# A change to a kernel

A Trainium2 kernel in raw Bass. Each change is traced through the code before it is run; then its result is given, and at the end why.

## The inputs

From the reference program:

~~~python
kernel_name = 'mk_seq_postln_d1_jaxref_r4_dfec09'
_drawn_inputs = setup_inputs
def setup_inputs(seed: int=0):
    np.random.seed(seed)
    _w = jnp.asarray
    def _L0_attn_setup():
        import jax, jax.numpy as jnp
        import numpy as np
        B, T, C = (4, 512, 256)
        NUM_HEADS = 16
        OUT_DIM = 256
        HEAD_DIM = OUT_DIM // NUM_HEADS
        key = jax.random.key(seed)
        kx, kk, kq, kv, kp = jax.random.split(key, 5)
        return {'x': jax.random.normal(kx, (B, T, C), dtype=jnp.float32), 'W_key': jax.random.normal(kk, (OUT_DIM, C), dtype=jnp.float32), 'W_query': jax.random.normal(kq, (OUT_DIM, C), dtype=jnp.float32), 'W_value': jax.random.normal(kv, (OUT_DIM, C), dtype=jnp.float32), 'W_proj': jax.random.normal(kp, (OUT_DIM, OUT_DIM), dtype=jnp.float32)}
    _L0_attn_in = _L0_attn_setup()
    def _L0_ffn_setup():
        import jax, jax.numpy as jnp
        import numpy as np
        DIM = 256
        NUM_EXPERTS = 8
        HIDDEN = 1024
        CAP_FACTOR = 2.0
        B, S = (4, 512)
        key = jax.random.key(seed)
        ks = jax.random.split(key, 6)
        scale_r = 1.0 / np.sqrt(DIM)
        scale_1 = 1.0 / np.sqrt(DIM)
        scale_2 = 1.0 / np.sqrt(HIDDEN)
        return {'x': jax.random.normal(ks[0], (B, S, DIM), dtype=jnp.float32), 'router_w': jax.random.uniform(ks[1], (NUM_EXPERTS, DIM), jnp.float32, -scale_r, scale_r), 'w1': jax.random.uniform(ks[2], (NUM_EXPERTS, DIM, HIDDEN), jnp.float32, -scale_1, scale_1), 'b1': jax.random.uniform(ks[3], (NUM_EXPERTS, HIDDEN), jnp.float32, -scale_1, scale_1), 'w2': jax.random.uniform(ks[4], (NUM_EXPERTS, HIDDEN, DIM), jnp.float32, -scale_2, scale_2), 'b2': jax.random.uniform(ks[5], (NUM_EXPERTS, DIM), jnp.float32, -scale_2, scale_2)}
    _L0_ffn_in = _L0_ffn_setup()
    _d = {'L0_attn_x': _L0_attn_in['x'], 'L0_attn_W_key': _L0_attn_in['W_key'], 'L0_attn_W_query': _L0_attn_in['W_query'], 'L0_attn_W_value': _L0_attn_in['W_value'], 'L0_attn_W_proj': _L0_attn_in['W_proj'], 'L0_ffn_router_w': _L0_ffn_in['router_w'], 'L0_ffn_w1': _L0_ffn_in['w1'], 'L0_ffn_b1': _L0_ffn_in['b1'], 'L0_ffn_w2': _L0_ffn_in['w2'], 'L0_ffn_b2': _L0_ffn_in['b2']}
    _x0 = _d['L0_attn_x']
    _d['L0_attn_x'] = jax.random.normal(jax.random.fold_in(jax.random.key(seed), 1), (8, 512, 256), dtype=_x0.dtype)
    del _x0
    return _d
def setup_inputs(seed=0):
    import zlib
    import numpy as np
    out = dict(_drawn_inputs(seed))
    spreads = {}
    factors = {'L0_ffn_b1': 8.0, 'L0_ffn_b2': 8.0}
    for name, (base, spread) in spreads.items():
        noise = np.random.default_rng([zlib.crc32(name.encode()), seed]).standard_normal(out[name].shape)
        drawn = base * np.exp(spread * noise) if base else spread * noise
        out[name] = jnp.asarray(drawn.astype(out[name].dtype))
    for name, factor in factors.items():
        out[name] = (out[name] * factor).astype(out[name].dtype)
    return out
~~~

## The kernel

This version passes the check below. Parts that the changes do not touch are left out, as marked.

~~~python
import numpy as np
import concourse.bass as bass
from concourse import mybir
from contextlib import ExitStack
F32 = mybir.dt.float32
F32R = mybir.dt.float32r
BF16 = mybir.dt.bfloat16
I32 = mybir.dt.int32
U32 = mybir.dt.uint32
ALU = mybir.AluOpType
ACT = mybir.ActivationFunctionType
AX = mybir.AxisListType
P = 128
B, T, C = 8, 512, 256
H, D = 16, 16
E, HID = 8, 1024
CAP = int(T * 2.0 / E) + 1
KC = C // P
TT = T // P
KH = HID // P
PAIRS = H // 2
GROUPS = H // 4
VW = 32
BIG_NEG = -1.0e30
EPS = 1e-5
S_SCALE = float(C) ** -1 * float(D) ** -0.5
O_SCALE = float(C) ** -0.5 * float(C) ** -0.5
K_PARTS = (0, 0, 1, 1, 0, 2)
Q_PARTS = (0, 1, 0, 1, 2, 0)
BLOCKS = len(K_PARTS) + len(Q_PARTS)
KQ = len(K_PARTS) * D
KM = KQ + 3
ST_UNITS = (((0, 0, 0),), ((0, 1, 0), (0, 3, 384)), ((0, 2, 0), (1, 2, 256)), ((1, 0, 0),), ((1, 1, 0), (1, 3, 384)))
UP = len(ST_UNITS)
ST_AT = {(h, kb): (u, c) for u, unit in enumerate(ST_UNITS) for h, kb, c in unit}
N_UNITS = [(qb, h - heads + 1, heads) for h in range(H) for qb, heads in ((3, 1), (2, 1), (1, 2), (0, 4)) if (h + 1) % heads == 0]
NU = len(N_UNITS)
N_QUARTER = NU // 4
ST_RING, N_RING, PT_RING = 2, 3, 4
STAGES = (
# ... lines 41 to 75 left out
SECOND_AT = (
# ... lines 77 to 83 left out
NAT_LEAD = 3
HH = H // 2
HALF = T // 2
B_AT = 64
EARLY = 6
ROUNDS = -(-CAP // 8)
PIECES = 4
CUT_AT = [(B - 1, 12 + 3 * piece) for piece in range(2 * PIECES)]
NEXT_CUT_AT, NEXT_LOW_AT = ((B, 1), (B, 12)), (B, 11)
PICK_AT = ((B - 2, 33), (B - 2, 35), (B, 3))
ROUND_AT = [(B - 1, place) for place in (11, 12, 14, 15, 17, 18, 20, 21, 23, 24, 26, 27, 29, 31, 33, 35, 37)]
STARTED = [(-2, stage, n) for stage in ("qk", "v", "stack") for n in range(4)]
STARTED += [(-1, stage, n) for stage in ("qk", "v") for n in range(4)]
STARTED += [(-1, "stack", 0), (-1, "nmcut", 0), (-1, "nm", 0)]
AV_PLACES = (4, 5, 6, 7)
BY_ACT = ("qk", "v", "nm", "ot")
BY_DVE = ("onorm", "proj", "pick", "picked")
def steps():
    for i in range(-3, B + 1):
        for g in range(4):
            nat_b, nat_0 = (4 * i + g + NAT_LEAD) // 4, (4 * i + g + NAT_LEAD) % 4 * N_QUARTER
            for k in range(10):
# ... lines 106 to 123 left out
                for gg, kk, stage, ahead, n in STAGES:
                    if (gg, kk) == (g, k) and 0 <= i + ahead < B and (i, stage, n) not in STARTED:
                        yield stage, i + ahead, n
                for gg, kk, stage, n in SECOND_AT:
# ... lines 128 to 146 left out
                if (i, place) == PICK_AT[2]:
                    yield "picked", 0, 0
                    yield "joined", 0, 0
                    yield "fetch", 0, 0
def numbers(stages):
    return {x: n for n, x in enumerate(x for x in steps() if x[0] in stages)}
def pick_round(nc, link, pool, best, at, r):
    src, eight = pool[r % 2], slice(8 * r, 8 * r + 8)
    link(nc.vector.max(best[:, eight], src[:, :]))
    link(nc.vector.max_index(at[:, eight], best[:, eight], src[:, :]))
    if r + 1 < ROUNDS:
        link(nc.vector.match_replace(pool[(r + 1) % 2][:, :], best[:, eight], src[:, :], -1.0))
def take_halves(nc, halves, scores, seqs):
    n = (seqs.stop - seqs.start) * E
    for half in range(2):
        yield nc.vector.tensor_copy(halves[:, :, half * B_AT:half * B_AT + n],
                                    scores[:, 2 * half:2 * half + 2, seqs, :].rearrange("p t b e -> p t (b e)"))
def put_halves(nc, ps, halves, n, ident):
    for t in range(2):
        ins = nc.tensor.transpose(ps[0:B_AT + n, t * P:(t + 1) * P], halves[:, t, 0:B_AT + n], ident[:, :])
    return ins
def turn_halves(nc, ps, best_f, best, n, ident):
    rows = B_AT + n
    for row, first, last, at in ((P, 0, 1, 0), (1, P, 0, 4 * n + B_AT)):
        for x, begin, col in ((best_f, first, 0), (best, first, n), (best, last, 3 * n), (best_f, last, 2 * n)):
            ins = nc.tensor.transpose(ps[0:row, at + col:at + col + rows], x[:, begin:begin + row], ident[0:rows, 0:rows])
    return ins
def piece_of(part, name, piece):
    if name == "w1":
        return part[:, piece * KC // PIECES, (piece % 2) * HID // 2:(piece % 2 + 1) * HID // 2]
    return part[:, piece * KH // PIECES:(piece + 1) * KH // PIECES, :]
def weight_parts(ahead, name, slot):
    m, n = (KC, HID) if name == "w1" else (KH, C)
    both = ahead[name][:, slot, :].bitcast(F32R).rearrange("p (i m n) -> p i m n", i=2, m=m)
    return both[:, 0, :, :], both[:, 1, :, :]
def attention(nc, block, both, ctx, xt_d, x_d, wqkv_d, wp_d, wpn_d, rw_d, x1_d, acc_d, ident, mirror, halves, scores, chosen, w1_d, w2_d, b1_d, ahead):
    def sb(name, shape, dt):
        return ctx.enter_context(nc.sbuf_tensor(name, shape, dt))
    def pb(name, shape, dt=F32):
        return ctx.enter_context(nc.psum_tensor(name, shape, dt))
    def sem(name):
        return both.enter_context(nc.semaphore(name))
# ... lines 189 to 293 left out
    part_d = nc.dram_tensor("part_d", [2, 2, 3, 2, P, T], BF16).ap()
# ... lines 295 to 297 left out
    def is_first(stage, b):
        return stage in ("qk", "v") and b == 0
    def stage_bank(stage, b, n):
        return st_ps[act_no[(stage, b, n)] % ST_RING] if is_first(stage, b) else stage_ps[turn_no[(stage, b, n)] % 2]
# ... lines 302 to 304 left out
        def store_rows(b):
            sp.wait_ge(x1_ready, TT * (b + 1))
            for dst in (x1_d, acc_d):
                sp.dma_start(dst[b * T:(b + 1) * T, :].rearrange("(t p) n -> p t n", p=P), res[:, b % 2, :, :]).then_inc(x1_out, 16)
        seen["store_rows"] = store_rows
        def load_xt(b):
            sp.dma_start(xt[:, :, :], xt_d[:, b * T:(b + 1) * T].rearrange("(k p) n -> p k n", p=P)).then_inc(xt_in, 16)
# ... lines 312 to 314 left out
        for stage, b, n in steps():
# ... lines 316 to 364 left out
    def _(pool):
        made = [0]
        def link(ins):
            made[0] += 1
            ins.then_inc(pool_step, 1)
            pool.wait_ge(pool_step, made[0])
# ... lines 371 to 385 left out
        for stage, b, n in steps():
# ... lines 387 to 421 left out
            elif stage == "cut" and b == 0:
# ... lines 423 to 426 left out
                nc.gpsimd.tensor_tensor(piece_of(lo, name, piece), piece_of(raw, name, piece),
                                        piece_of(hi, name, piece).bitcast(F32), ALU.subtract).then_inc(cut, 1)
            elif stage == "fetch":
                pool.wait_ge(dve_free, dve_no[("picked", 0, 0)] + 1)
                pool.wait_ge(x1_out, 32 * EARLY)
# ... lines 432 to 437 left out
        def finish_row(b, n):
            act.wait_ge(rstd_ready, b + 1)
            row = res[:, b % 2, n, :]
            nc.scalar.activation(row, row, ACT.Identity, bias=shift[:, n:n + 1], scale=rstd[:, n:n + 1]).then_inc(x1_ready, 1)
        def exponentials(b):
            act.wait_ge(lg_ready, b + 1)
            if b >= 1:
                act.wait_ge(scored, b)
            nc.scalar.activation(lge[:, :, :], lg[:, :, :], ACT.Exp).then_inc(lexp, 1)
        seen.update(finish_row=finish_row, exponentials=exponentials)
        for stage, b, n in steps():
# ... lines 449 to 520 left out
        def link(ins):
            made[0] += 1
            ins.then_inc(dve_step, 1)
            dve.wait_ge(dve_step, made[0])
# ... lines 525 to 528 left out
        def logits(b):
            u = scores[:, :, b, :]
            dve.wait_ge(dve_free, dve_no[("proj", b, TT - 1)] + 1)
            link(nc.vector.tensor_reduce(out=lmax[:, :], in_=u, axis=AX.X, op=ALU.max))
            if b >= 1:
                dve.wait_ge(lexp, b)
            link(nc.vector.tensor_tensor(lg[:, :, :], u, lmax[:, :].unsqueeze(2).to_broadcast([P, TT, E]), ALU.subtract))
            dve.wait_ge(rstd_ready, b + 1)
            nc.vector.tensor_tensor(lg[:, :, :], lg[:, :, :], rstd[:, :].unsqueeze(2).to_broadcast([P, TT, E]), ALU.mult).then_inc(lg_ready, 1)
        def shares(b):
            dve.wait_ge(lexp, b + 1)
            link(nc.vector.tensor_reduce(out=lsum[:, :], in_=lge[:, :, :], axis=AX.X, op=ALU.add))
            link(nc.vector.reciprocal(linv[:, :], lsum[:, :]))
            nc.vector.tensor_tensor(scores[:, :, b, :], lge[:, :, :], linv[:, :].unsqueeze(2).to_broadcast([P, TT, E]), ALU.mult).then_inc(scored, 1)
        seen.update(logits=logits, shares=shares)
        for stage, b, n in steps():
# ... lines 545 to 666 left out
        for stage, b, n in steps():
# ... lines 668 to 732 left out
                which, half_ = n % 2, n // 2
                pe.wait_ge(x_hi, b + 1)
                cols = slice(which * C + half_ * P, which * C + half_ * P + P)
                for at, (w, x) in enumerate(((w_hi, xt_hi), (w_lo, xt_hi), (w_hi, xt_lo))):
                    if at == 2:
                        pe.wait_ge(x_split, b + 1)
                    for k in range(KC):
                        ins = nc.tensor.matmul(ps[:, :], w[:, k, cols], x[:, k, :], start=at + k == 0, stop=at == 2 and k == KC - 1)
                ins.then_inc(act_ready, 1)
            elif stage == "v":
                if b == 0 and n == 0:
                    pe.wait_ge(rw_split, 1)
                toks = slice(n * P, (n + 1) * P)
                for at, (w, x) in enumerate(((w_hi, xt_hi), (w_hi, xt_lo), (w_lo, xt_hi))):
                    for k in range(KC):
                        ins = nc.tensor.matmul(ps[:, 0:C + E], x[:, k, toks], w[:, k, 2 * C:3 * C + E],
                                               start=at + k == 0, stop=at == 2 and k == KC - 1)
                ins.then_inc(act_ready, 1)
            elif stage == "centre":
                pe.wait_ge(rw_mean, 1)
                pe.wait_ge(rw_in, 16)
                for k in range(KC):
                    ins = nc.tensor.matmul(av_ps[:, 0:E], mean_of[:, :], rw[:, k, :], start=k == 0, stop=k == KC - 1)
                ins.then_inc(rw_mean, 1)
            elif stage == "fold":
                pe.wait_ge(wpn_in, 16)
                pe.wait_ge(rw_split, 1)
                for m in range(KC):
                    for k in range(KC):
                        ins = nc.tensor.matmul(av_ps[:, m * E:(m + 1) * E], wpn[:, k, m * P:(m + 1) * P], rw[:, k, :],
                                               start=k == 0, stop=k == KC - 1)
                ins.then_inc(rw_fold, 1)
            elif stage == "nm":
                pe.wait_ge(nm_parts, 2 * b + n + 1)
                for t in range(TT):
                    ins = nc.tensor.transpose(ps[:, :].bitcast(BF16)[0:3 * HH, t * P:(t + 1) * P], nm3[:, t, :, :].rearrange("p i h -> p (i h)"), ident_b[:, :])
                ins.then_inc(act_ready, 1)
            elif stage == "ot":
                pe.wait_ge(dve_free, dve_no[("onorm", b, 3)] + 1)
                for t in range(TT):
                    ins = nc.tensor.transpose(ps[:, t * P:(t + 1) * P], o_nat[:, t, n * P:(n + 1) * P], ident[:, :])
                ins.then_inc(act_ready, 1)
            elif stage == "proj":
                if b == 0 and n == 0:
                    pe.wait_ge(wp_in, 16)
                    pe.wait_ge(wp_ready, 1)
                pe.wait_ge(act_free, act_no[("ot", b, 1)] + 1)
                toks = slice(n * P, (n + 1) * P)
                for k in range(KC):
                    ins = nc.tensor.matmul(ps[:, 0:C + E], o_t[:, k, toks], wp[:, k, :], start=k == 0, stop=k == KC - 1)
                ins.then_inc(dve_ready, 1)
            elif stage == "pick":
                pe.wait_ge(scored, EARLY)
                pe.wait_ge(halved, 2)
                put_halves(nc, ps, halves, early, ident).then_inc(dve_ready, 1)
            elif stage == "picked":
                pe.wait_ge(best_ready, 1)
                turn_halves(nc, ps, best_f, best, early, ident).then_inc(dve_ready, 1)
            elif stage == "joined":
                pe.wait_ge(sides_in, 2)
                pe.wait_ge(bases, 3)
                nc.tensor.matmul(stage_bank("picked", b, n)[:, 0:2 * early], mirror[:, :], sides[:, 2 * early + B_AT:],
                                 start=True, stop=True).then_inc(mirrored, 1)
    return seen
LEFT = B
CHUNKS = ((0, 1, 2), (3, 4, 5), (6, 7, LEFT))
NC = len(CHUNKS)
LATE = B - EARLY
JOBS = [(0, 0), (0, 1), (1, 0), (1, 1), (0, 2), (1, 2)] + [(e, c) for e in range(2, E - 1) for c in range(NC)]
JOBS += [(E - 1, c) for c in (2, 0, 1)]
NQ = len(JOBS)
H_RING, Y_RING, TOK_RING, G_RING = 3, 2, 3, 3
TURN_AT, FETCH_AT = 6, 5
LO_BY_POOL = 2
PICKED_AT, JOINED_AT = (2, 1), (2, 2)
ROWS_AT, LAST_ROWS_AT = (-1, 3), (0, 1)
ROUNDS_IN = (3, 8, 6)
DOWN_AT = (2, 5, 8)
SHORT_DOWN_AT = (0, 1, 3)
def reach(tile):
    return EARLY * T if tile < EARLY else B * T
def rows_of(tile):
    return B if tile == LEFT else P
def job(q):
    e, c = JOBS[q]
    return e, CHUNKS[c], sum(rows_of(j) for j in CHUNKS[c])
FIRST_JOB = {e: min(q for q in range(NQ) if JOBS[q][0] == e) for e in range(E)}
LAST_JOB = {e: max(q for q in range(NQ) if JOBS[q][0] == e) for e in range(E)}
ON_CHIP = CHUNKS[JOBS[NQ - 1][1]]
FINISH = [((NQ - 2, 0), "load", 6), ((NQ - 2, 1), "load", 7), ((NQ - 2, 2), "norm", 6), ((NQ - 2, 4), "norm", 7)]
FINISH += [((NQ - 2, 8), "load", b) for b in (0, 1, 2) + ON_CHIP]
FINISH += [((NQ - 2, 8), "norm", 0), ((NQ - 2, 9), "norm", 1), ((NQ - 1, 4), "norm", 2)]
ON_CHIP_AT = [((NQ - 3, 1), "place", 0)] + [((NQ - 2, 2 + 2 * n), "spot", b) for n, b in enumerate(ON_CHIP)]
ON_CHIP_AT += [((NQ - 1, 7), "spread", ON_CHIP[0]), ((NQ - 1, 7), "norm", ON_CHIP[0])]
ON_CHIP_AT += [((NQ - 1, 8), stage, b) for b in ON_CHIP[1:] for stage in ("spread", "norm")]
NORMS = [b for _, stage, b in FINISH + ON_CHIP_AT if stage == "norm"]
FIN_NO = {b: n for n, b in enumerate(NORMS)}
FIN_OWN = 4
def low_at(stage, e, piece):
    if e == 1:
        return -1, 4 + piece
    q, m = cut_at("cut1" if stage == "low1" else "cut2", e)
    m += (2 if stage == "low1" else 3) + piece
    return q + m // (KH + 2), m % (KH + 2)
def cut_at(stage, e):
    if stage == "cut1":
        return FIRST_JOB[e] - 2, 1
    return max(FIRST_JOB[e] - 2, LAST_JOB[e - 2] + 1 if e >= 2 else 0), 4
def expert_steps():
    rounds = 0
    yield "turn", 0, 0
    yield "lastlog", 0, 0
    for q in range(-1, NQ):
        for m in range(KH + 2):
            if q + 1 < NQ and m < KH:
                yield "up", q + 1, m
            if (q, m) == ROWS_AT:
                yield "rows", 0, 0
            if (q, m) == LAST_ROWS_AT:
                yield "lastrows", 0, 0
            for e in range(2, E):
                for stage in ("cut1", "cut2"):
                    if (q, m) == cut_at(stage, e):
                        yield stage, e, 0
            if q + 1 < len(ROUNDS_IN) and (m + 1) * ROUNDS_IN[q + 1] // (KH + 1) > m * ROUNDS_IN[q + 1] // (KH + 1):
                yield "round", 0, rounds
                rounds += 1
            for at, stage, b in FINISH:
                if (q, m) == at:
                    yield stage, b, 0
            if (q, m) == PICKED_AT:
                yield "picked", 0, 0
            if (q, m) == JOINED_AT:
                yield "joined", 0, 0
            if m == (1 if q < 0 else TURN_AT + 2 if q + 2 == LAST_JOB[0] else TURN_AT) and q + 2 < NQ:
                yield "turn", q + 2, 0
            if m == FETCH_AT and TOK_RING <= q + 3 < NQ:
                yield "fetch", q + 3, 0
            down_at = SHORT_DOWN_AT if q == NQ - 2 else DOWN_AT
            if q >= 0 and m in down_at:
                yield "down", q, down_at.index(m)
            for at, stage, b in ON_CHIP_AT:
                if (q, m) == at:
                    yield stage, b, 0
            for e in range(1, E):
                for stage in ("low1", "low2") if e > 1 else ("low2",):
                    for piece in range(PIECES):
                        if (q, m) == low_at(stage, e, piece):
                            yield stage, e, piece
def adds_before():
    out = {}
    for q, (e, c) in enumerate(JOBS):
        for j in CHUNKS[c]:
            out[q, j] = {}
            for x in range(B + 1) if j == LEFT else (j, LEFT):
                adders = [JOBS[qq][0] for qq in range(q) if x in CHUNKS[JOBS[qq][1]]]
                out[q, j][x] = max([n + 1 for n, adder in enumerate(adders) if adder != e], default=0)
    return out
ADDS = adds_before()
def experts(nc, block, both, ctx, seen, x1_d, acc_d, w1_d, w2_d, b2_d, out_d, ident, mirror, halves, scores, chosen, ahead):
    def sb(name, shape, dt):
        return ctx.enter_context(nc.sbuf_tensor(name, shape, dt))
    def sem(name):
        return both.enter_context(nc.semaphore(name))
    late = LATE * E
    tok_no, gate, left_f, left_gate = (chosen[n] for n in ("tok_no", "gate", "left_f", "left_gate"))
    both_halves = B_AT + late
    row_pool = [sb(f"late_pool{n}", [both_halves, HALF], F32) for n in range(2)]
    best = sb("late_best", [both_halves, 8 * ROUNDS], F32)
    best_at = sb("late_best_at", [both_halves, 8 * ROUNDS], U32)
    best_f = sb("late_best_f", [both_halves, 8 * ROUNDS], F32)
    sides = sb("late_sides", [P, 4 * late + B_AT], F32)
    ends = sb("late_ends", [1, 4 * late + B_AT], F32)
    first_side = sb("late_first_side", [P, late], F32)
    no = sb("late_no", [P, late], F32)
    end_gate = sb("late_end_gate", [1, late], F32)
    end_side = sb("late_end_side", [1, late], F32)
    end_no = sb("late_end_no", [1, late], F32)
    base_i = sb("late_base_i", [P, LATE, E], I32)
    lbase_i = sb("lbase_i", [B, E], I32)
    left_no = sb("left_no", [B, E], U32)
    b1 = ahead["b1"]
    b2 = sb("b2", [P, E, C], F32)
    w1_raw, w2_raw = ahead["w1_raw"], ahead["w2_raw"]
    w1_hi, w1_lo = zip(*(weight_parts(ahead, "w1", slot) for slot in range(2)))
    w2_hi, w2_lo = zip(*(weight_parts(ahead, "w2", slot) for slot in range(2)))
    tok = [ahead["tok0"], ahead["tok1"]] + [sb(f"tok{n}", [P, 3, C], F32) for n in range(2, TOK_RING)]
    tt_hi = sb("tt_hi", [P, TOK_RING, KC, 3 * P], F32R)
    tt_lo = sb("tt_lo", [P, TOK_RING, KC, 3 * P], F32R)
    g = sb("g", [P, G_RING, 3 * P], F32)
    h_hi = sb("h_hi", [P, 2, KH, 3 * P], F32R)
    h_lo = sb("h_lo", [P, 2, KH, 3 * P], F32R)
    y = sb("y", [P, B + 1, C], F32)
    fin_own = sb("fin", [P, FIN_OWN, TT, C], F32)
    fin = [fin_own[:, n, :, :] for n in range(FIN_OWN)]
    for raw in (w1_raw[:, :, :].rearrange("p k n -> p (k n)"), w2_raw[:, :, :].rearrange("p m n -> p (m n)")):
        fin += [raw[:, n * TT * C:(n + 1) * TT * C].rearrange("p (t n) -> p t n", t=TT) for n in range(2)]
    stats2 = sb("stats2", [P, TT, 6], F32)
    mv2 = sb("mv2", [P, B, TT, 2], F32)
    ve2 = sb("ve2", [P, B, TT], F32)
    nmean = sb("nmean", [P, B, TT], F32)
    half2 = sb("half2", [P, TT], F32)
    rstd2 = sb("rstd2", [P, B, TT], F32)
    shift2 = sb("shift2", [P, B, TT], F32)
    place = sb("place", [P, T], F32)
    spot_no = sb("spot_no", [P, len(ON_CHIP)], F32)
    spots = [buf[:, :, :].rearrange("p a c -> p (a c)")[:, 0:T] for buf in tok]
    tp_ps = [ctx.enter_context(nc.psum_tensor(f"tp_ps{n}", [P, T], F32)) for n in range(KC)]
    h_ps = [ctx.enter_context(nc.psum_tensor(f"h_ps{n}", [P, T], F32)) for n in range(H_RING)]
    y_ps = [ctx.enter_context(nc.psum_tensor(f"y_ps{n}", [P, T], F32)) for n in range(Y_RING)]
    pick_ps = ctx.enter_context(nc.psum_tensor("pick_ps", [P, T], F32))
# ... lines 944 to 959 left out
    w1_cut, w2_cut = ahead["w1_cut"], ahead["w2_cut"]
    tok_in = [ahead["tok_in0"], ahead["tok_in1"]] + [sem(f"tok_in{n}") for n in range(2, TOK_RING)]
    tp_done = sem("tp_done")
    tp_hi = sem("tp_hi")
    tp_lo = sem("tp_lo")
    h_done = sem("h_done")
    g_done = sem("g_done")
    g_hi, g_lo = sem("g_hi"), sem("g_lo")
    y_done = sem("y_done")
    y_out = sem("y_out")
    y_ready = sem("y_ready")
    added = [sem(f"added{n}") for n in range(B + 1)]
    fin_in = [sem(f"fin_in{n}") for n in range(B)]
    fin_step = sem("fin_step")
    fin_var, fin_rstd, fin_done = sem("fin_var"), sem("fin_rstd"), sem("fin_done")
    fin_out = sem("fin_out")
    placed, spotted = sem("placed"), sem("spotted")
    spread_done, spread_in = sem("spread_done"), sem("spread_in")
    @block.sync
    def _(sp):
        def load_w1(e):
            sp.wait_ge(w1_cut, PIECES * e)
            sp.dma_start(w1_raw[:, :, :], w1_d[e].rearrange("(k p) n -> p k n", p=P)).then_inc(w1_in, 16)
        def load_w2(e):
            sp.wait_ge(w2_cut, PIECES * e)
            sp.dma_start(w2_raw[:, :, :], w2_d[e].rearrange("(k p) n -> p k n", p=P)).then_inc(w2_in, 16)
        sp.dma_start(b2[:, :, :], b2_d.rearrange("e c -> (e c)").rearrange("(o n) -> o n", o=1).to_broadcast([P, E * C])).then_inc(b2_in, 16)
        load_w1(2)
        for stage, q, n in expert_steps():
            if stage == "lastrows":
                seen["store_rows"](B - 1)
            elif stage == "low1" and n == PIECES - 1 and q + 1 < E:
                load_w1(q + 1)
            elif stage == "low2" and n == PIECES - 1 and q + 1 < E:
                load_w2(q + 1)
            elif stage == "load":
                at = FIN_NO[q]
                sp.wait_ge(added[q], 16 * (E - 1 if q in ON_CHIP else E))
                sp.wait_ge(added[LEFT], 16 * E)
                if at >= FIN_OWN:
                    sp.wait_ge(w1_cut, PIECES * E)
                    sp.wait_ge(w2_cut, PIECES * E)
                sp.dma_start(fin[at], acc_d[q * T:(q + 1) * T, :].rearrange("(t p) n -> p t n", p=P)).then_inc(fin_in[at], 16)
            elif stage == "joined":
                sp.wait_ge(left_out, 2)
                sp.dma_start(left_f[EARLY:B, :], end_no[:, :]).then_inc(left_in, 16)
                sp.dma_start(left_gate[EARLY:B, :], end_gate[:, :]).then_inc(left_in, 16)
        for half in range(2):
            rows = slice(half * TT // 2, (half + 1) * TT // 2)
            sp.wait_ge(fin_done, TT * (B - 1) + (half + 1) * TT // 2)
            sp.dma_start(out_d[NORMS[-1] * T:(NORMS[-1] + 1) * T, :].rearrange("(t p) n -> p t n", p=P)[:, rows, :],
                         fin[B - 1][:, rows, :]).then_inc(fin_out, 16)
        sp.wait_ge(fin_out, 16 * (B + 1))
    @block.gpsimd
    def _(pool):
        def choice(e, j):
            return left_no[:, e:e + 1] if j == LEFT else tok_no[:, j, e:e + 1]
        def gather(q):
            e, tiles, _ = job(q)
            if q >= TOK_RING:
                pool.wait_ge(tp_done, KC * (q - TOK_RING + 1))
            if LEFT in tiles:
                pool.wait_ge(picked, 2)
                pool.wait_ge(seen["x1_out"], 32 * B)
            for at, j in enumerate(tiles):
                nc.gpsimd.indirect_dma_start(tok[q % TOK_RING][0:rows_of(j), at, :], None, x1_d[0:reach(j), :],
                                             bass.IndirectOffsetOnAxis(ap=choice(e, j), axis=0)).then_inc(tok_in[q % TOK_RING], 16)
        nc.gpsimd.iota(base_i[:, :, :], pattern=[[T, LATE], [0, E]], base=EARLY * T + HALF, channel_multiplier=0).then_inc(bases, 1)
        nc.gpsimd.iota(lbase_i[:, :], pattern=[[0, E]], base=0, channel_multiplier=T).then_inc(bases, 1)
        nc.gpsimd.memset(half2[:, :], -0.5).then_inc(bases, 1)
        pool.wait_ge(seen["dve_free"], seen["dve_last"])
        gather(2)
        for stage, q, n in expert_steps():
            if stage == "fetch":
                gather(q)
            elif stage == "up" and q < LO_BY_POOL:
                _, _, cols = job(q)
                at = KH * q + n
                if q >= 2 and n == 0:
                    pool.wait_ge(y_done, 3 * (q - 1))
                pool.wait_ge(g_hi, at + 1)
                nc.gpsimd.tensor_tensor(h_lo[:, q % 2, n, 0:cols], g[:, at % G_RING, 0:cols],
                                        h_hi[:, q % 2, n, 0:cols].bitcast(F32), ALU.subtract).then_inc(g_lo, 1)
            elif stage == "place":
                nc.gpsimd.iota(place[:, :].bitcast(I32), pattern=[[1, T]], base=0, channel_multiplier=0).then_inc(placed, 1)
            elif stage == "down" and q < NQ - 1:
                e, tiles, _ = job(q)
                j = tiles[n]
                pool.wait_ge(y_ready, 3 * q + n + 1)
                for other, count in ADDS[q, j].items():
                    if count:
                        pool.wait_ge(added[other], 16 * count)
                nc.gpsimd.indirect_dma_start(acc_d[0:reach(j), :], bass.IndirectOffsetOnAxis(ap=choice(e, j), axis=0),
                                             y[0:rows_of(j), j, :], None, compute_op=ALU.add).then_inc(added[j], 16)
            elif stage == "norm":
                at = FIN_NO[q]
                pool.wait_ge(bases, 3)
                pool.wait_ge(fin_var, 2 * (at + 1))
                nc.gpsimd.tensor_tensor(rstd2[:, at, :], ve2[:, at, :], half2[:, :], ALU.pow).then_inc(fin_rstd, 1)
                pool.wait_ge(fin_rstd, 2 * at + 1)
                nc.gpsimd.tensor_tensor(shift2[:, at, :], nmean[:, at, :], rstd2[:, at, :], ALU.mult).then_inc(fin_rstd, 1)
    @block.scalar
    def _(act):
        for stage, q, n in expert_steps():
            if stage == "turn":
                _, _, cols = job(q)
                for k in range(KC):
                    act.wait_ge(tp_done, KC * q + k + 1)
                    if q >= TOK_RING:
                        act.wait_ge(h_done, KH * (q - TOK_RING + 1))
                    nc.scalar.activation(tt_hi[:, q % TOK_RING, k, 0:cols], tp_ps[k][:, 0:cols], ACT.Copy).then_inc(tp_hi, 1)
            elif stage == "up":
                e, _, cols = job(q)
                at = KH * q + n
                if at == 0:
                    act.wait_ge(ahead["b1_in"], 16)
                act.wait_ge(h_done, at + 1)
                if at >= G_RING:
                    act.wait_ge(g_lo, at - G_RING + 1)
                nc.scalar.activation(g[:, at % G_RING, 0:cols], h_ps[at % H_RING][:, 0:cols], ACT.Gelu,
                                     bias=b1[:, e, n:n + 1]).then_inc(g_done, 1)
                if q >= 2 and n == 0:
                    act.wait_ge(y_done, 3 * (q - 1))
                act.wait_ge(g_done, at + 1)
                nc.scalar.activation(h_hi[:, q % 2, n, 0:cols], g[:, at % G_RING, 0:cols], ACT.Copy).then_inc(g_hi, 1)
            elif stage in ("cut1", "cut2"):
                raw, hi, came, done = (w1_raw, w1_hi, w1_in, w1_top) if stage == "cut1" else (w2_raw, w2_hi, w2_in, w2_top)
                if q >= 2 and stage == "cut1":
                    act.wait_ge(h_done, KH * (LAST_JOB[q - 2] + 1))
                elif q >= 2:
                    act.wait_ge(y_done, 3 * (LAST_JOB[q - 2] + 1))
                act.wait_ge(came, 16 * (q + 1))
                nc.scalar.activation(hi[q % 2], raw[:, :, :], ACT.Copy).then_inc(done, PIECES)
            elif stage == "lastlog":
                seen["exponentials"](B - 1)
            elif stage == "lastrows":
                for t in range(TT):
                    seen["finish_row"](B - 1, t)
        def store(b, at):
            act.wait_ge(fin_done, TT * (at + 1))
            act.dma_start(out_d[b * T:(b + 1) * T, :].rearrange("(t p) n -> p t n", p=P), fin[at]).then_inc(fin_out, 16)
        for b, at in FIN_NO.items():
            act.wait_ge(fin_rstd, 2 * (at + 1))
            for t in range(TT):
                row = fin[at][:, t, :]
                total = spread_ps[-1][t // 2][:, t % 2 * C:(t % 2 + 1) * C] if b == ON_CHIP[-1] else row
                nc.scalar.activation(row, total, ACT.Identity, bias=shift2[:, at, t:t + 1], scale=rstd2[:, at, t:t + 1]).then_inc(fin_done, 1)
            if at:
                store(NORMS[at - 1], at - 1)
    @block.vector
    def _(dve):
        made = [0]
        def link(ins):
            made[0] += 1
            ins.then_inc(dve_step2, 1)
            dve.wait_ge(dve_step2, made[0])
        for stage, q, n in expert_steps():
            if stage == "turn":
                _, _, cols = job(q)
                for k in range(KC):
                    dve.wait_ge(tp_hi, KC * q + k + 1)
                    nc.vector.tensor_tensor(tt_lo[:, q % TOK_RING, k, 0:cols], tp_ps[k][:, 0:cols],
                                            tt_hi[:, q % TOK_RING, k, 0:cols].bitcast(F32), ALU.subtract).then_inc(tp_lo, 1)
            elif stage == "lastlog":
                seen["logits"](B - 1)
                seen["shares"](B - 1)
                dve.wait_ge(seen["scored"], B)
                for ins in take_halves(nc, halves, scores, slice(EARLY, B)):
                    ins.then_inc(halved, 1)
            elif stage == "round":
                if n == 0:
                    dve.wait_ge(rows_ready, 1)
                    nc.vector.tensor_copy(row_pool[0][:, :], pick_ps[0:both_halves, 0:HALF]).then_inc(rows_taken, 1)
                    dve.wait_ge(rows_taken, 1)
                pick_round(nc, link, row_pool, best, best_at, n)
                if n == ROUNDS - 1:
                    nc.vector.tensor_copy(best_f[:, :], best_at[:, :]).then_inc(best_ready, 1)
            elif stage == "picked":
                dve.wait_ge(best_t, 1)
                nc.vector.tensor_copy(sides[:, :], pick_ps[:, 0:4 * late + B_AT]).then_inc(sides_in, 1)
                nc.vector.tensor_copy(ends[:, :], pick_ps[0:1, 4 * late + B_AT:8 * late + 2 * B_AT]).then_inc(sides_in, 1)
            elif stage == "joined":
                second = [pick_ps[:, at * late:(at + 1) * late] for at in range(2)]
                dve.wait_ge(sides_in, 2)
                a_no, a_by, b_no, b_by = (ends[:, at:at + late] for at in (0, late, 2 * late + B_AT, 3 * late + B_AT))
                link(nc.vector.tensor_tensor(end_side[:, :], a_by, b_by, ALU.is_ge))
                nc.vector.tensor_tensor(end_gate[:, :], a_by, b_by, ALU.max).then_inc(left_out, 1)
                link(nc.vector.scalar_tensor_tensor(end_no[:, :], a_no, -float(HALF), b_no, ALU.add, ALU.subtract))
                link(nc.vector.tensor_tensor(end_no[:, :], end_no[:, :], end_side[:, :], ALU.mult))
                nc.vector.scalar_tensor_tensor(end_no[:, :], end_no[:, :], float(HALF), b_no, ALU.add, ALU.add).then_inc(left_out, 1)
                dve.wait_ge(mirrored, 1)
                link(nc.vector.tensor_tensor(first_side[:, :], sides[:, late:2 * late], second[1], ALU.is_ge))
                link(nc.vector.tensor_tensor(gate[:, EARLY:B, :].rearrange("p b e -> p (b e)"), sides[:, late:2 * late], second[1], ALU.max))
                link(nc.vector.scalar_tensor_tensor(no[:, :], sides[:, 0:late], -float(HALF), second[0], ALU.add, ALU.subtract))
                link(nc.vector.tensor_tensor(no[:, :], no[:, :], first_side[:, :], ALU.mult))
                link(nc.vector.tensor_tensor(no[:, :], no[:, :], second[0], ALU.add))
                nc.vector.tensor_tensor(tok_no[:, EARLY:B, :], no[:, :].rearrange("p (b e) -> p b e", b=LATE), base_i[:, :, :], ALU.add).then_inc(picked, 1)
                dve.wait_ge(left_in, 32)
                dve.wait_ge(seen["left_in"], 32)
                nc.vector.tensor_tensor(left_no[:, :], left_f[:, :], lbase_i[:, :], ALU.add).then_inc(picked, 1)
            elif stage in ("low1", "low2"):
                name, raw, hi, lo, top, done = (("w1", w1_raw, w1_hi, w1_lo, w1_top, w1_cut) if stage == "low1" else
                                                ("w2", w2_raw, w2_hi, w2_lo, w2_top, w2_cut))
                dve.wait_ge(top, PIECES * (q + 1))
                nc.vector.tensor_tensor(piece_of(lo[q % 2], name, n), piece_of(raw, name, n),
                                        piece_of(hi[q % 2], name, n).bitcast(F32), ALU.subtract).then_inc(done, 1)
            elif stage == "up" and q >= LO_BY_POOL:
                _, _, cols = job(q)
                at = KH * q + n
                if q >= 2 and n == 0:
                    dve.wait_ge(y_done, 3 * (q - 1))
                if q == LO_BY_POOL and n == 0:
                    dve.wait_ge(g_lo, at)
                dve.wait_ge(g_hi, at + 1)
                nc.vector.tensor_tensor(h_lo[:, q % 2, n, 0:cols], g[:, at % G_RING, 0:cols],
                                        h_hi[:, q % 2, n, 0:cols].bitcast(F32), ALU.subtract).then_inc(g_lo, 1)
            elif stage == "down":
                e, tiles, _ = job(q)
                j, at = tiles[n], 3 * q + n
                rows, before = rows_of(j), sum(j in CHUNKS[c] for _, c in JOBS[:q])
                dve.wait_ge(y_done, at + 1)
                if at == 0:
                    dve.wait_ge(b2_in, 16)
                if before:
                    dve.wait_ge(added[j], 16 * before)
                nc.vector.tensor_tensor(y[0:rows, j, :], y_ps[at % Y_RING][0:rows, 0:C], b2[0:rows, e, :], ALU.add).then_inc(y_out, 1)
                if q == NQ - 1:
                    continue
                dve.wait_ge(y_out, at + 1)
                by = left_gate[:, e:e + 1] if j == LEFT else gate[:, j, e:e + 1]
                nc.vector.tensor_scalar(y[0:rows, j, :], y[0:rows, j, :], by, None, ALU.mult).then_inc(y_ready, 1)
            elif stage == "spot":
                n, e = ON_CHIP.index(q), JOBS[NQ - 1][0]
                dve.wait_ge(tp_done, KC * NQ)
                if q == ON_CHIP[0]:
                    dve.wait_ge(placed, 1)
                    link(nc.vector.tensor_copy(place[:, :], place[:, :].bitcast(I32)))
                link(nc.vector.tensor_scalar_add(spot_no[:, n:n + 1], tok_no[:, q, e:e + 1], -float(q * T)))
                nc.vector.tensor_scalar(spots[n], place[:, :], spot_no[:, n:n + 1], gate[:, q, e:e + 1], ALU.is_equal, ALU.mult).then_inc(spotted, 1)
            elif stage == "spread" and q != ON_CHIP[-1]:
                n, at = ON_CHIP.index(q), FIN_NO[q]
                dve.wait_ge(fin_in[at], 16)
                for half in range(2):
                    rows = fin[at][:, 2 * half:2 * half + 2, :].rearrange("p t n -> p (t n)")
                    dve.wait_ge(spread_done, TT * n + 2 * half + 2)
                    nc.vector.tensor_tensor(rows, spread_ps[n][half][:, :], rows, ALU.add).then_inc(spread_in, 1)
            elif stage == "norm":
                at = FIN_NO[q]
                dve.wait_ge(fin_in[at], 16)
                if q in ON_CHIP[:-1]:
                    dve.wait_ge(spread_in, 2 * (ON_CHIP.index(q) + 1))
                for t in range(TT):
                    rows = fin[at][:, t, :]
                    if q == ON_CHIP[-1]:
                        dve.wait_ge(spread_done, TT * (len(ON_CHIP) - 1) + t // 2 * 2 + 2)
                        rows = spread_ps[-1][t // 2][:, t % 2 * C:(t % 2 + 1) * C]
                    nc.vector.bn_stats(stats2[:, t, :], rows).then_inc(fin_step, 1)
                dve.wait_ge(fin_step, 2 * TT * at + TT)
                for t in range(TT):
                    nc.vector.bn_aggr(mv2[:, at, t, :], stats2[:, t, :]).then_inc(fin_step, 1)
                dve.wait_ge(fin_step, 2 * TT * (at + 1))
                nc.vector.tensor_scalar_add(ve2[:, at, :], mv2[:, at, :, 1], EPS).then_inc(fin_var, 1)
                nc.vector.tensor_scalar_mul(nmean[:, at, :], mv2[:, at, :, 0], -1.0).then_inc(fin_var, 1)
    @block.tensor
    def _(pe):
        for stage, q, n in expert_steps():
            e, tiles, cols = job(q) if stage in ("turn", "up", "down") else (0, (), 0)
            if stage == "turn":
                pe.wait_ge(tok_in[q % TOK_RING], 48 * (q // TOK_RING + 1))
                for k in range(KC):
                    if q:
                        pe.wait_ge(tp_lo, KC * (q - 1) + k + 1)
                    for at, j in enumerate(tiles):
                        rows = rows_of(j)
                        ins = nc.tensor.transpose(tp_ps[k][:, at * P:at * P + rows], tok[q % TOK_RING][0:rows, at, k * P:(k + 1) * P],
                                                  ident[0:rows, 0:rows])
                    ins.then_inc(tp_done, 1)
            elif stage == "rows":
                pe.wait_ge(seen["dve_free"], seen["dve_last"])
                pe.wait_ge(seen["scored"], B)
                pe.wait_ge(halved, 2)
                put_halves(nc, pick_ps, halves, late, ident).then_inc(rows_ready, 1)
            elif stage == "picked":
                pe.wait_ge(best_ready, 1)
                turn_halves(nc, pick_ps, best_f, best, late, ident).then_inc(best_t, 1)
            elif stage == "joined":
                pe.wait_ge(sides_in, 2)
                nc.tensor.matmul(pick_ps[:, 0:2 * late], mirror[:, :], sides[:, 2 * late + B_AT:],
                                 start=True, stop=True).then_inc(mirrored, 1)
            elif stage == "up":
                at = KH * q + n
                if n == 0:
# ... lines 1252 to 1258 left out
                for i, (w, x, k) in enumerate(terms):
                    ins = nc.tensor.matmul(h_ps[at % H_RING][:, 0:cols], w[e % 2][:, k, units], x[:, q % TOK_RING, k, 0:cols],
                                           start=i == 0, stop=i == len(terms) - 1)
                ins.then_inc(h_done, 1)
            elif stage == "down":
                at, rows = 3 * q + n, rows_of(tiles[n])
                if n == 0:
                    pe.wait_ge(w2_cut, PIECES * (e + 1))
                    if q < NQ - 2:
                        pe.wait_ge(g_hi, KH * (q + 1))
                        pe.wait_ge(g_lo, KH * (q + 1))
                if at >= Y_RING:
                    pe.wait_ge(y_out, at - Y_RING + 1)
                toks = slice(n * P, n * P + rows)
                terms = [(x, w, m) for m in range(KH) for x, w in ((h_hi, w2_hi), (h_lo, w2_hi), (h_hi, w2_lo))]
                for i, (x, w, m) in enumerate(terms):
                    if n == 0 and q >= NQ - 2 and i % 3 == 0:
                        pe.wait_ge(g_hi, KH * q + m + 1)
                        pe.wait_ge(g_lo, KH * q + m + 1)
                    ins = nc.tensor.matmul(y_ps[at % Y_RING][0:rows, 0:C], x[:, q % 2, m, toks], w[e % 2][:, m, :],
                                           start=i == 0, stop=i == len(terms) - 1)
                ins.then_inc(y_done, 1)
            elif stage == "spread":
                n = ON_CHIP.index(q)
                if n == 0:
                    pe.wait_ge(tp_lo, KC * NQ)
                    pe.wait_ge(g_done, KH * NQ)
                    pe.wait_ge(picked, 2)
                pe.wait_ge(spotted, n + 1)
# ... lines 1288 to 1290 left out
                for t in range(TT):
# ... lines 1292 to 1294 left out
                    if t == 0:
                        pe.wait_ge(y_out, 3 * (NQ - 1) + n + 1)
                    nc.tensor.matmul(bank, spots[n][:, t * P:(t + 1) * P], y[:, q, :], start=not summed, stop=True).then_inc(spread_done, 1)
def build(nc, xt_d, x_d, wqkv_d, wp_d, wpn_d, rw_d, w1_d, b1_d, w2_d, b2_d, out_d):
    x1_d = nc.dram_tensor("x1", [B * T, C], F32).ap()
    acc_d = nc.dram_tensor("acc", [B * T, C], F32).ap()
    with ExitStack() as both:
        def sb(name, shape, dt):
            return both.enter_context(nc.sbuf_tensor(name, shape, dt))
# ... lines 1304 to 1313 left out
        ahead = {
# ... lines 1315 to 1321 left out
            "b1_in": both.enter_context(nc.semaphore("b1_in")),
            "w1_top": both.enter_context(nc.semaphore("w1_top")),
            "w2_top": both.enter_context(nc.semaphore("w2_top")),
            "w1_cut": both.enter_context(nc.semaphore("w1_cut")),
            "w2_cut": both.enter_context(nc.semaphore("w2_cut")),
            "w1_in": both.enter_context(nc.semaphore("w1_in")),
            "w2_in": both.enter_context(nc.semaphore("w2_in")),
            "tok_in0": both.enter_context(nc.semaphore("tok_in0")),
            "tok_in1": both.enter_context(nc.semaphore("tok_in1")),
# ... lines 1331 to 1336 left out
def kernel(L0_attn_x, L0_attn_W_key, L0_attn_W_query, L0_attn_W_value, L0_attn_W_proj,
# ... lines 1338 to 1356 left out
    args = [nc.dram_tensor(n, a.shape, mybir.dt.from_np(a.dtype), kind="ExternalInput").ap() for n, a in arrays.items()]
    out = nc.dram_tensor("out_0", (B * T, C), F32, kind="ExternalOutput").ap()
# ... lines 1359 to 1362 left out
~~~

## The check

Each version is built for the chip and then run in the instruction-level simulator with its race detector on. The run must end, and the outputs must be finite and agree with the reference within bounds. A version can fail by a data race, a semaphore race, a deadlock, NaN or inf, wrong values, a read of memory that it has not written, or a refusal by the build. The simulator fills memory that was never written with NaN and refuses most reads of bytes that still belong to an earlier tile.

## Change 1, to the kernel above

~~~diff
--- before.py
+++ after.py
@@ -803,10 +803,10 @@
 NQ = len(JOBS)
 H_RING, Y_RING, TOK_RING, G_RING = 3, 2, 3, 3
 TURN_AT, FETCH_AT = 6, 5
-LO_BY_POOL = 2
+LO_BY_POOL = (1, 2)
 PICKED_AT, JOINED_AT = (2, 1), (2, 2)
 ROWS_AT, LAST_ROWS_AT = (-1, 3), (0, 1)
-ROUNDS_IN = (3, 8, 6)
+ROUNDS_IN = (1, 8, 8)
 DOWN_AT = (2, 5, 8)
 SHORT_DOWN_AT = (0, 1, 3)
 def reach(tile):
@@ -1032,11 +1032,13 @@
         for stage, q, n in expert_steps():
             if stage == "fetch":
                 gather(q)
-            elif stage == "up" and q < LO_BY_POOL:
+            elif stage == "up" and q in LO_BY_POOL:
                 _, _, cols = job(q)
                 at = KH * q + n
                 if q >= 2 and n == 0:
                     pool.wait_ge(y_done, 3 * (q - 1))
+                if q == LO_BY_POOL[0] and n == 0:
+                    pool.wait_ge(g_lo, at)
                 pool.wait_ge(g_hi, at + 1)
                 nc.gpsimd.tensor_tensor(h_lo[:, q % 2, n, 0:cols], g[:, at % G_RING, 0:cols],
                                         h_hi[:, q % 2, n, 0:cols].bitcast(F32), ALU.subtract).then_inc(g_lo, 1)
@@ -1163,12 +1165,12 @@
                 dve.wait_ge(top, PIECES * (q + 1))
                 nc.vector.tensor_tensor(piece_of(lo[q % 2], name, n), piece_of(raw, name, n),
                                         piece_of(hi[q % 2], name, n).bitcast(F32), ALU.subtract).then_inc(done, 1)
-            elif stage == "up" and q >= LO_BY_POOL:
+            elif stage == "up" and q not in LO_BY_POOL:
                 _, _, cols = job(q)
                 at = KH * q + n
                 if q >= 2 and n == 0:
                     dve.wait_ge(y_done, 3 * (q - 1))
-                if q == LO_BY_POOL and n == 0:
+                if q == LO_BY_POOL[-1] + 1 and n == 0:
                     dve.wait_ge(g_lo, at)
                 dve.wait_ge(g_hi, at + 1)
                 nc.vector.tensor_tensor(h_lo[:, q % 2, n, 0:cols], g[:, at % G_RING, 0:cols],
~~~

### Trace

1. The diff, hunk by hunk.
- Constants: `LO_BY_POOL` goes from 2 to the tuple (1, 2). `ROUNDS_IN` goes from (3, 8, 6) to (1, 8, 8), which moves the "round" steps (`row_pool`, `best`, `best_at`).
- gpsimd: the "up" subtraction into `h_lo` runs for jobs 1 and 2, with a new `pool.wait_ge(g_lo, at)` at job 1, n 0.
- vector: the same subtraction runs for job 0 and jobs 3 onward. Its handover wait on `g_lo` moves to job 3, n 0.

2. Do the rounds still total ROUNDS? CAP is 512*2/8+1 = 129, so ROUNDS = 17, and 1+8+8 = 17. For q=-1 the test `(m + 1) * 1 // 9 > m * 1 // 9` holds only at m=8. For q=0 and q=1 it holds at m=1..8. Round 0 falls at (-1,8), after PE's "rows" at (-1,3); round 16 falls at (1,8), before "picked" at (2,1). The count and the order hold.

3. Are the `g_lo` increments ordered across engines? Vector makes 1..8 for job 0. Pool at job 1, n 0 has at=8 and waits for 8, then makes 9..16 and, for job 2, 17..24. Vector at job 3, n 0 has at=24 and waits for 24 before making 25. Each handover is closed by `wait_ge(g_lo, at)`, so no two engines increment it unordered.

4. Can `h_lo` slots be overwritten too early? Job 2 on Pool writes slot 0 after `pool.wait_ge(y_done, 3)`. PE's job 0 "down" had waited for `g_lo` 8, so vector's writes and PE's reads are finished. Job 3 on vector writes slot 1 after `y_done` 6. The `g` ring: ACT rewrites slot at%3 only after `g_lo` at-2. These accesses are ordered.

5. First trips: vector order at q=-1 is turn 0, lastlog, up 0 n 0 (waits `g_hi` 1), up 0 n 1, turn 1, and so on. ACT and PE have the same step order, and ACT's `exponentials` is fed by vector's `logits` in the preceding lastlog step. Vector job 0 reaches `g_lo` 8 at (-1,7), with low2 pieces for e=1 between; their `w2_top` source before the expert steps is left out. Nothing printed makes a cycle here. Both operands of Pool's subtraction are SBUF, which GpSimd may touch.

6. Middle trip, Pool at q=0: up 1 n 0..7 occurs at (0,0)..(0,7), with down 0 at m=2, 5, 8 and fetch 3 at m=5. JOBS[3] = (1,1), tiles 3, 4, 5, no LEFT; `gather(3)` waits for `tp_done` 2, already due from turn 0. Pool passes, with `g_lo` at 16 after up 1 n 7.

7. Pool at q=1: the new work is up 2 n m at (1,m). Down 1 n 0 at (1,2) waits for `y_ready` 4, which follows PE down 1 n 0; that needs `g_lo` 16, present. At (1,5) the generator yields "up" 2,5 first, then "fetch" q+3 = 4, because `m == FETCH_AT`. JOBS[4] is (0,2) and CHUNKS[2] is (6, 7, LEFT), so `if LEFT in tiles: pool.wait_ge(picked, 2)` applies. Pool has then made at=16..21, so `g_lo` = 22. Up 2,6 and up 2,7 lie behind this wait on the same queue.

8. Who raises `picked` to 2, and can that engine arrive? The two printed increments are in vector's "joined" step, at JOINED_AT = (2,2). Before it, vector's queue holds "up" 3,0 at (2,0), which has the condition `q == LO_BY_POOL[-1] + 1 and n == 0`, thus `dve.wait_ge(g_lo, 24)`. Increments 23 and 24 come only from Pool's up 2,6 and 2,7. Vector's "joined" follows its wait for 24; Pool's 23 follows its wait for `picked` 2. This is a closed cycle.

9. Can another engine break it? ACT's `g` write for at=25 needs `g_lo` 23, so ACT stalls as well, and no other engine increments `g_lo` for job 2. In the old code Pool also stood at this gather until (2,2), but vector made job 2's `g_lo` increments, so "joined" could be reached. Moving the rounds does not help: "joined" stays at (2,2). The Trainium skill's page "Debugging Trainium Hangs" names an unsatisfiable set of semaphore waits as a usual cause of a hang, which is this shape.

10. Weighing: the handovers, slot reuse and round count close. The cycle between `picked` 2 on Pool and `g_lo` 24 on vector depends only on program order, so it is met on every schedule, and no data or semaphore fault was found before it. The run is expected to stop with Pool at gather 4 and vector held no later than up 3,0.

Verdict before the run: it deadlocks (chance of passing: 2 in 100).

### Result

The version deadlocked.

~~~text
DeadlockException: Deadlock detected!
simulate(): machine quiescent with 11 timeline(s) still parked — deadlock:
  Core 0: DVE waits for PL, PL waits for DVE.
  Core 0: DVE is stuck at I-10258 (EventSemaphore, just before kernel.py:1176): g_lo (Sem181) is 22 and must be >= 24. PL I-8174 (TensorTensor, kernel.py:1043) would add 1, but comes 9 instructions after I-8159, where PL is stuck; 169 more instructions would add to it.
  Core 0: PL is stuck at I-8159 (EventSemaphore, just before kernel.py:1025): picked (Sem172) is 0 and must be >= 2. DVE I-10287 (TensorTensor, kernel.py:1158) would add 1, but comes 16 instructions after I-10258, where DVE is stuck; 1 more instruction would add to it.
  Core 0: ACT is stuck at I-9005 (Activation, kernel.py:1081): g_lo (Sem181) is 22 and must be >= 23. PL I-8174 (TensorTensor, kernel.py:1043) would add 1, but comes 9 instructions after I-8159, where PL is stuck; 169 more instructions would add to it.
  Core 0: PE is stuck at I-11676 (Matmult, kernel.py:1249): sides_in2 (Sem170) is 0 and must be >= 2. DVE I-10263 (TensorCopy, kernel.py:1141) would add 1, but comes 3 instructions after I-10258, where DVE is stuck; 1 more instruction would add to it.
  Core 0: SP is stuck at I-8027 (DMACopy, kernel.py:1005): left_out2 (Sem168) is 0 and must be >= 2. DVE I-10270 (TensorTensor, kernel.py:1148) would add 1,
~~~

## Trying a fix

Steps 7 and 8 found this cycle. PL stands at I-8159, `picked` 0 of 2, in `gather(4)`; DVE stands at I-10258, `g_lo` 22 of 24. The repair must put Pool's steps up 2,6 and up 2,7 ahead of that gather; moving this one fetch keeps the new engine split.

~~~diff
--- before.py
+++ after.py
@@ -867,5 +867,5 @@
             if m == (1 if q < 0 else TURN_AT + 2 if q + 2 == LAST_JOB[0] else TURN_AT) and q + 2 < NQ:
                 yield "turn", q + 2, 0
-            if m == FETCH_AT and TOK_RING <= q + 3 < NQ:
+            if m == (KH if q + 1 == LO_BY_POOL[-1] else FETCH_AT) and TOK_RING <= q + 3 < NQ:
                 yield "fetch", q + 3, 0
             down_at = SHORT_DOWN_AT if q == NQ - 2 else DOWN_AT
~~~

The fetch of job 4 moves from (1,5) to (1,8), after up 2,7 at (1,7). Pool then raises `g_lo` to 24 before it waits for `picked`, so vector passes up 3,0 and reaches "joined" at (2,2). The gather still precedes turn 4 at (2,8). Only Pool's down 1 n 2 waits behind it, and vector needs no `added` from that before "joined". The remaining risk is a race in the left-out memory layout, which the deadlock may have hidden; it looks small. Chance of passing: 88 in 100.

The patched version passed the check.

The run confirms that the cycle is gone; the patched version was not run on a chip. The patch cures the fault and keeps the change's engine split. "The repair must put" is too strong: vector reaching "joined" ahead of its up 3,0 would break the cycle too. The patch gives up the fetch's place ahead of Pool's down 1 n 1, and it ties that place to `LO_BY_POOL[-1]`, though the need comes also from `LEFT` in job 4.

## Why change 1 failed

The rule that decides this comes from the code: each engine runs its own list in order, so a wait blocks every later increment on that engine. In the passing kernel Pool stood at the same gather, but vector made job 2's `g_lo` increments (`q >= LO_BY_POOL`), so it could reach "joined". A chip would hang too: the cycle lies in program order and depends on no timing.

The trace in hindsight. Steps 7 and 8 decided it, and they hold. Step 9's prediction that ACT stalls is confirmed by the message. Step 5 rested on a left-out source for `w2_top`; the run reached the later waits, so that did not block it. The round count in step 2 recounts to 17, and the patched version keeps `ROUNDS_IN` at (1, 8, 8) and the handovers of step 3, so neither fails the check.

To carry over. When work that other engines wait for moves to another engine's queue, list every wait already standing in that queue before the moved increments, and check whether the engine that satisfies it first waits, directly or through another engine, for those increments.
